# A change to a kernel

A Trainium2 kernel in raw Bass. Each change is traced through the code before it is run; then its result is given, and at the end why.

## The inputs

The reference program's inputs, by name, type and shape:

~~~text
x: float32 [8, 1024, 512]
cond_1024: float32 [8, 512]
L0_cond_Wqkv: float32 [512, 1536]
L0_cond_bqkv: float32 [1536]
L0_cond_Wproj: float32 [512, 512]
L0_cond_bproj: float32 [512]
L0_cond_W1: float32 [512, 2048]
L0_cond_b1: float32 [2048]
L0_cond_W2: float32 [2048, 512]
L0_cond_b2: float32 [512]
L0_cond_Wt: float32 [512, 3072]
L0_cond_bt: float32 [3072]
L0_cond_g1: float32 [512]
L0_cond_be1: float32 [512]
L0_cond_g2: float32 [512]
L0_cond_be2: float32 [512]
L1_cond_w_proj: float32 [1024, 512]
L1_cond_b_proj: float32 [1024]
L1_cond_rms_weight: float32 [512]
~~~

## The kernel

This version passes the check below. Parts that the changes do not touch are left out, as marked.

~~~python
import numpy as np
from contextlib import ExitStack
import concourse.bass as bass
from concourse import mybir
def build_block(nc, t, out):
    fp32 = mybir.dt.float32
    fp32r = mybir.dt.float32r
    ALU = mybir.AluOpType
    ACT = mybir.ActivationFunctionType
    AX = mybir.AxisListType
    B, L, D = t["x"].shape
    P = 128
    H, HD = 16, 32
# ... lines 14 to 16 left out
    CH = 512
    NCH = L // CH
    TT = CH // P
    NG = H * HD // P
    GH = P // HD
    KT = L // P
    LN_EPS, RMS_EPS, Q_EPS = 1e-5, 1e-6, 1e-5
    SCALE = float(HD) ** -0.5
    ROUND = 12582912.0
    NC = B * NCH
    RAW = 3 * D // 2
    WR = t["w_proj"].shape[0] // P
    BT, GAMMA, BETA, BQK, B1 = 0, (24, 32), (28, 36), 40, 48
    GATE1, GATE1_BIAS, GATE2, GATE2_BIAS, RMS_SCALE, RMS_SHIFT = range(6)
    PARTS = 3 * HD
    ROWS = PARTS + 2
    NU = B * NG * NCH
# ... lines 34 to 47 stand in the diff
    NPC = KM // HB
    TR, SIDE, MM = (0, 1), 2, (3, 4, 5, 6, 7)
    SMAX, ST, PV_BANK, DEN_BANK = (0, 1, 2), (3, 4, 5), 6, 7
    ACC, TR2, UP = (0, 1, 2, 3), (4, 5), (6, 7)
    whole = ExitStack()
    with whole:
        def sem(name):
            return whole.enter_context(nc.semaphore(name))
        def sems(name, n):
            return [sem(f"{name}{i}") for i in range(n)]
        ALIGN = 32
        holes = [[(nc.sbuf_base + ALIGN - 1) // ALIGN * ALIGN, nc.sbuf_top // ALIGN * ALIGN]]
        class Region:
            def __init__(self, top=False):
                self.spans, self.top = [], top
            def __call__(self, name, shape, dt=fp32):
# ... lines 64 to 72 left out
                self.spans.append((at, at + size))
                return nc.alloc_sbuf_tensor_at(name, shape, dt, offset=at)
            def close(self):
                cuts = sorted([list(x) for x in self.spans] + [x for x in holes if x[0] < x[1]])
                holes[:] = []
                for lo, hi in cuts:
                    if holes and holes[-1][1] == lo:
                        holes[-1][1] = hi
                    else:
                        holes.append([lo, hi])
# ... lines 83 to 93 left out
        h_full = [s1(f"h_full{i}", [P, CH]) for i in range(2)]
        hT = [(s1(f"hT_hi{i}", [P, KD, CH], fp32r), s1(f"hT_lo{i}", [P, KD, CH], fp32r))
              for i in range(2)]
        qk_out = [s1(f"qk_out{i}", [P, 2, CH], fp32r) for i in range(3)]
# ... lines 98 to 117 left out
        cq = sq("cq", [B, D])
        cq_tmp = sq("cq_tmp", [B, D])
        cqT = sq("cqT", [P, KD, B])
        small = sq("small", [P, 16])
        ones_sq = sq("ones_sq", [P, P])
        out_bias = sq("out_bias", [B, 3, D])
        emb = sq("emb", [B, 2, D])
        sq.close()
        early = Region(top=True)
        wproj_region = Region(top=True)
        k_stack = [early("k_stack0", [ROWS, GH, L], fp32r)]
        q_stack = [None, early("q_stack1", [ROWS, GH, CH], fp32r)]
        v_group = [early("v_group0", [P, KT, P])]
        q_stack[0] = early("q_stack0", [ROWS, GH, CH], fp32r)
        max_part = early("max_part", [P, N_MAX])
# ... lines 133 to 139 stand in the diff
        s2 = Region()
        project_region = Region(top=True)
# ... lines 142 to 149 stand in the diff
        gated = [project_region(f"gated{i}", [P, D]) for i in range(2)]
        gates = [s2("gates_other", [P, D]), project_region("gates_last", [P, D])]
        den_turned = project_region("den_turned", [P, CH])
        den_inv = project_region("den_inv", [P, CH // HD])
        weighted = [project_region(f"weighted{i}", [P, CH]) for i in range(2)]
        last = Region(top=True)
        gate1_bias = last("gate1_bias", [P, D])
        s2.close()
        early.close()
        s3 = Region()
        w_raw_region = Region(top=True)
        w_raw = [w_raw_region(f"w_raw{i}", [P, HB * D]) for i in range(3)]
        x1 = [last("x1_0", [P, TT, D])]
        xn_mlp = last("xn2", [P, TT, D])
        w1_hi, w1_lo, w2_hi, w2_lo = [], [], [], []
        def piece_buffers(count):
            for n in range(len(w1_hi), len(w1_hi) + count):
                w1_hi.append(s3(f"w1_hi{n}", [P, KD, HB * P], fp32r))
                w1_lo.append(s3(f"w1_lo{n}", [P, KD, HB * P], fp32r))
                w2_hi.append(s3(f"w2_hi{n}", [P, HB, D], fp32r))
                w2_lo.append(s3(f"w2_lo{n}", [P, HB, D], fp32r))
        piece_buffers(NPC // 2)
        h_hi = s3("h2_hi", [P, KD, CH], fp32r)
        h_lo = s3("h2_lo", [P, KD, CH], fp32r)
        g_full = [s3(f"g_full{i}", [P, CH]) for i in range(2)]
        work = [s3(f"work{i}", [P, CH]) for i in range(2)]
        g_parts = [s3(f"g_parts{i}", [P, 2, CH], fp32r) for i in range(3)]
# ... lines 177 to 185 left out
        x1.append(s3("x1_1", [P, TT, D]))
        y_out = [s3(f"y_out{i}", [P, D]) for i in range(2)]
        psum = whole.enter_context(nc.psum_tensor("psum", [P, 8, 512], fp32))
# ... lines 189 to 201 left out
        act_wprojhi, dve_wprojlo = sem("act_wprojhi"), sem("dve_wprojlo")
        a_cond, a_vec, a_bv, a_wtg = sem("a_cond"), sem("a_vec"), sem("a_bv"), sem("a_wt_gate")
        a_wt, a_wraw, a_x = sems("a_wt", 2), sems("a_wraw", KD), sems("a_x", 2)
        a_qk, a_v = sems("a_qk", 3), sems("a_v", 3)
        a_rowb, a_rows, a_wp, a_cq, a_ob = (sem("a_row_bias"), sem("a_rows"), sem("a_wp"),
                                            sem("a_cq"), sem("a_out_bias"))
        a_wproj = sem("a_wproj")
        pe_smax, dve_smax, dve_gather = sem("pe_smax"), sem("dve_smax"), sem("dve_gather")
        dve_neghi = sem("dve_neghi")
        pe_st, act_exp, pe_pv, act_weighted = (sem("pe_st"), sem("act_exp"), sem("pe_pv"),
                                               sem("act_weighted"))
        pool_sum, pe_den, dve_turned, dve_recip, dve_spread, dve_attn = (
            sem("pool_sum"), sem("pe_den"), sem("dve_turned"), sem("dve_recip"),
            sem("dve_spread"), sem("dve_attn"))
        act_ahi, pool_alo, pe_proj2, dve_gated = (sem("act_ahi"), sem("pool_alo"),
# ... lines 217 to 222 stand in the diff
        dve_norm2, act_sqrt2, dve_xn2 = sem("dve_norm2"), sem("act_sqrt2"), sem("dve_xn2")
        pe_tr2, dve_full2, act_h2, dve_lo2 = (sem("pe_tr2"), sem("dve_full2"), sem("act_h2"),
                                              sem("dve_lo2"))
        pe_up, act_g, act_ghi, dve_glo, pe_down = (sem("pe_up"), sem("act_g"), sem("act_ghi"),
                                                   sem("dve_glo"), sem("pe_down"))
        dve_y2, dve_x2, act_sq, dve_rms, act_rms = (sem("dve_y2"), sem("dve_x2"), sem("act_sq"),
                                                    sem("dve_rms"), sem("act_rms"))
        dve_out, pool_out, pool_bias = sem("dve_out"), sem("pool_out"), sem("pool_bias")
        def side_step(c, j):
# ... lines 232 to 239 stand in the diff
            sp.dma_start(cond[:, :], t["cond"]).then_inc(a_cond, 16)
            sp.dma_start(x_bufs[0][:, :, :], x_chunk(0)).then_inc(a_x[0], 16)
            for name, at, n in (("bt", 0, 24), ("g1", 24, 4), ("be1", 28, 4), ("g2", 32, 4),
                                ("be2", 36, 4), ("bqkv", 40, 8), ("b1", 48, KM)):
                sp.dma_start(vec_rows[at:at + n, :],
                             t[name][0:n * P].rearrange("(n p) -> n p", p=P)).then_inc(a_vec, 16)
            wt_view = t["Wt"].rearrange("(k p) n -> p k n", p=P)
            sp.dma_start(wt[0][:, :, 0:2 * D], wt_view[:, :, 0:2 * D]).then_inc(a_wt[0], 16)
            for k in range(KD):
                sp.dma_start(wqkv_raw[k][:, :],
                             t["Wqkv"][k * P:(k + 1) * P, 0:RAW]).then_inc(a_wraw[k], 16)
            for k in range(KD):
                sp.wait_ge(act_wsplit, k + 1)
                sp.wait_ge(pool_wsplit, k + 1)
                sp.dma_start(wqkv_raw[k][:, :],
# ... lines 255 to 261 left out
            for c in range(NC):
                b, half = divmod(c, NCH)
# ... lines 264 to 267 left out
                for j in range(2 * KD):
# ... lines 269 to 271 left out
                    sp.dma_start(
                        qk_dram[b, :, j * P:(j + 1) * P, half * CH:(half + 1) * CH]
# ... lines 274 to 278 left out
                for i in range(TT):
                    n = c * TT + i
                    at = half * CH + i * P
# ... lines 282 to 284 left out
        def x_chunk(c):
            b, half = divmod(c, NCH)
            return t["x"][b, half * CH:(half + 1) * CH, :].rearrange("(t p) d -> p t d", p=P)
# ... lines 288 to 312 left out
                sp.wait_ge(dve_rows, 7)
                sp.dma_start(rows_dram[4:6, :, :].rearrange("n b d -> b n d"),
                             emb[:, :, :]).then_inc(a_rows, 16)
        def sp_early_load(sp, j):
            if j == 0:
                sp.wait_ge(a_rows, 48)
                for i in range(3):
                    sp.wait_ge(a_qk[i], 16 * ((2 * 2 * KD + 2 - i) // 3))
                load_keys(sp, 0)
            elif j == 1:
                load_q(sp, 0)
            elif j == 2:
                load_q(sp, 1)
            elif j == 3:
                for i in range(3):
# ... lines 328 to 334 stand in the diff
            at = D + g * P
            for n, part in enumerate((0, 1, 0)):
                sp.dma_start(
                    k_stack[G % 2][n * HD:(n + 1) * HD, :, :].bitcast(fp32),
                    qk_dram[b, part, at:at + P, :].rearrange("(h d) t -> d h t", h=GH)
                ).then_inc(a_k[G % 2], 16)
        def load_values(sp, G):
            b, g = divmod(G, NG)
            sp.dma_start(v_group[G % 2][:, :, :],
                         v_dram[b, :, g * P:(g + 1) * P].rearrange("(k p) f -> p k f", p=P)
                         ).then_inc(a_vg[G % 2], 16)
        def load_q(sp, u):
            G, h = divmod(u, NCH)
            b, g = divmod(G, NG)
            for n, part in enumerate((0, 0, 1)):
                sp.dma_start(
                    q_stack[u % 3][n * HD:(n + 1) * HD, :, :].bitcast(fp32),
                    qk_dram[b, part, g * P:(g + 1) * P, h * CH:(h + 1) * CH]
                    .rearrange("(h d) t -> d h t", h=GH)).then_inc(a_q[u % 3], 16)
        def send_max(sp, u):
            sp.wait_ge(dve_neghi, u + 1)
            sp.wait_ge(dve_smax, ring_of_send(u) + 1)
            if u >= 3:
                sp.wait_ge(pe_st, (u - 2) * 32)
            for n, m in enumerate((negmax_hi, negmax_lo)):
                sp.dma_start(q_stack[u % 3][PARTS + n:PARTS + n + 1, :, :].bitcast(fp32),
                             m[:, :].bitcast(fp32)).then_inc(a_m[u % 3], 16)
# ... lines 362 to 368 stand in the diff
                if between:
                    between()
                pe.matmul(dst, lh, rh, start=n == 0, stop=False)
                pe.matmul(dst, lh, rl, start=False, stop=False)
                last = pe.matmul(dst, ll, rh, start=False, stop=n == len(terms) - 1)
            return last
        def pe_setup_part(pe):
            pe.wait_ge(act_silu, 1)
            pe.wait_ge(pool_const, 2)
            for k in range(KD):
                i = pe.transpose(psum[:, MM[0], k * B:(k + 1) * B], silu[:, k * P:(k + 1) * P],
                                 ident[0:B, 0:B])
            i.then_inc(pe_setup, 1)
            pe.wait_ge(a_vec, 7 * 16)
            pe.transpose(psum[:, MM[1], 0:64], vec_rows[:, :],
# ... lines 384 to 448 left out
        def pe_maximum(pe, at):
            u, n = divmod(at.n, N_MAX)
# ... lines 451 to 454 left out
            h, rest = divmod(n, TT * NCH)
            i, kh = divmod(rest, NCH)
# ... lines 457 to 461 left out
            pe.matmul(psum[:, SMAX[at.turn % 3], :], q_stack[u % 3][0:PARTS, h, i * P:(i + 1) * P],
                      k_stack[G % 2][0:PARTS, h, kh * CH:(kh + 1) * CH], start=True,
                      stop=True).then_inc(pe_smax, 1)
            at.turn += 1
        def pe_send_max(pe, at, u):
            pe.wait_ge(dve_smax, at.turn - 2)
            pe.wait_ge(dve_gather, u + 1)
            pe.transpose(psum[0:GH * TT, SMAX[at.turn % 3], 0:P], max_q[:, :],
                         ident[:, :]).then_inc(pe_smax, 1)
            at.turn += 1
        def pe_stage1(pe, at):
# ... lines 473 to 477 left out
            def early():
                if at.n < N_MAX + LEAD:
                    pe_maximum(pe, at)
            for c in range(NC):
# ... lines 482 to 486 left out
                for j in range(3 * KD):
# ... lines 488 to 509 left out
                    three_pass(pe, psum[:, MM[n % 5], :], terms,
                               early if last else None).then_inc(pe_proj1, 1)
                    if KD <= j < 2 * KD and not last:
                        pe_features(pe, c + 1, j - KD)
                    if j < 2 * KD:
                        pe_side_work(pe, side_step(c, j))
        def act_stage1(act):
            act.wait_ge(a_cond, 16)
            act.activation(silu[:, :], cond[:, :], ACT.Silu).then_inc(act_silu, 1)
            act_sqrt(act, 0)
            act_split_wqkv(act, 0)
            for f in range(KD):
                act_feature(act, 0, f)
            act_split_wqkv(act, 1)
            for c in range(NC):
                last = c == NC - 1
# ... lines 526 to 532 stand in the diff
                    act.wait_ge(pe_proj1, c * 12 + j + 1)
                    if n == 0:
                        act.wait_ge(dve_setup, 2)
                    if n >= 3:
                        act.wait_ge(a_qk[n % 3], 16 * (n // 3))
                    act.activation(qk_out[n % 3][:, 0, :], psum[:, MM[(c * 12 + j) % 5], :],
                                   ACT.Identity,
                                   bias=cols[:, BQK + j:BQK + j + 1]).then_inc(act_qk, 1)
                    if j == 1 and not last:
                        act_sqrt(act, c + 1)
                    if j >= KD and not last:
                        act_feature(act, c + 1, j - KD)
                    k = side_step(c, j)
                    if k is not None and 15 <= k <= 36 and k % 3 == 0:
                        r = k // 3 - 5
# ... lines 548 to 566 left out
        def dve_normalise(dve, c):
# ... lines 568 to 579 left out
            dve.tensor_scalar(inv_std[:, :], moments[:, :, 1], LN_EPS, None,
                              ALU.add).then_inc(dve_norm1, 1)
# ... lines 582 to 590 left out
        def dve_norm_vectors(dve, half):
# ... lines 592 to 599 left out
            dve.tensor_tensor(shift, view[:, 0, :, :], col(bt_at), ALU.add)
            dve.scalar_tensor_tensor(scale, view[:, 1, :, :], 1.0, col(bt_at + KD), ALU.add,
                                     ALU.add).then_inc(side_free, 1)
# ... lines 603 to 606 left out
            dve.tensor_tensor(shift, shift, tmp[:, :, :], ALU.add).then_inc(dve_ln, 1)
            dve.tensor_tensor(scale, scale, col(GAMMA[half]), ALU.mult).then_inc(dve_ln, 1)
        def dve_feature(dve, c, f):
# ... lines 610 to 617 left out
            dve.tensor_scalar(h_full[n % 2][:, :], psum[:, TR[n % 2], :],
                              ln_scale[:, 0, f, b:b + 1], ln_shift[:, 0, f, b:b + 1], ALU.mult,
                              ALU.add).then_inc(dve_full, 1)
# ... lines 621 to 628 left out
        def dve_side_work(dve, k):
            if k == 1:
                dve_norm_vectors(dve, 1)
            elif k in (2, 3):
# ... lines 633 to 637 left out
                dve.tensor_tensor(rows[:, 0, :], psum[0:B, SIDE, :], row_bias[:, 0, :],
                                  ALU.add).then_inc(side_free, 1)
# ... lines 640 to 642 left out
            elif k in (5, 6, 7, 8):
# ... lines 644 to 648 left out
                for r in (2 * (k - 5), 2 * (k - 5) + 1):
                    dve.tensor_reduce(small[:, 8 + r:9 + r], wp[:, r, :], axis=AX.X, op=ALU.add,
# ... lines 651 to 664 left out
            elif k is not None and 12 <= k <= 33 and k % 3 == 0:
# ... lines 666 to 669 left out
                dve.tensor_scalar(o[:, :], i, small[:, 2:3], ROUND, ALU.mult,
                                  ALU.add).then_inc(dve_side, 1)
# ... lines 672 to 680 left out
                dve.tensor_tensor(i, i, o[:, :], ALU.add).then_inc(dve_side, 1)
            elif k == 36:
# ... lines 683 to 696 left out
                dve.tensor_scalar(cq_tmp[:, :], cq[:, :], small[0:B, 7:8], ROUND, ALU.mult,
                                  ALU.add).then_inc(dve_side, 1)
# ... lines 699 to 708 left out
                dve.tensor_tensor(cq[:, :], cq[:, :], cq_tmp[:, :],
                                  ALU.add).then_inc(dve_side, 1)
# ... lines 711 to 714 left out
            elif k == 40:
                dve.wait_ge(a_ob, 48)
                for n in range(2):
                    dve.wait_ge(pe_side, 15 + n)
                    dve.tensor_tensor(emb[:, n, :], psum[0:B, SIDE, :], out_bias[:, n, :],
                                      ALU.add).then_inc(side_free, 1)
                dve.wait_ge(side_free, 16)
                dve.scalar_tensor_tensor(emb[:, 0, :], emb[:, 0, :], 1.0, out_bias[:, 2, :],
                                         ALU.add, ALU.mult).then_inc(dve_rows, 3)
        def dve_maximum(dve, at):
            u, n = divmod(at.n, N_MAX)
# ... lines 726 to 734 left out
            if n == N_MAX - 1:
# ... lines 736 to 741 left out
        def dve_send_max(dve, at, u):
# ... lines 743 to 746 left out
            dve.tensor_scalar(negmax_hi[:, :], psum[0:GH * TT, bank, 0:P], -1.0, None,
                              ALU.mult).then_inc(dve_neghi, 1)
            dve.wait_ge(dve_neghi, u + 1)
            dve.scalar_tensor_tensor(negmax_lo[:, :], psum[0:GH * TT, bank, 0:P], -1.0,
# ... lines 751 to 753 left out
        def dve_stage1(dve, at):
# ... lines 755 to 757 left out
            dve.wait_ge(pe_setup, 2)
            dve.tensor_copy(cols[:, :], psum[:, MM[1], 0:64]).then_inc(dve_setup, 1)
            dve_normalise(dve, 0)
            dve_norm_vectors(dve, 0)
            for f in range(KD):
                dve_feature(dve, 0, f)
                if f:
                    dve_feature_lo(dve, 0, f - 1)
            dve_feature_lo(dve, 0, KD - 1)
            def early(count):
                for _ in range(count):
                    if at.n < N_MAX + LEAD:
                        dve_maximum(dve, at)
            for c in range(NC):
                last = c == NC - 1
# ... lines 773 to 779 stand in the diff
                    n = c * 2 * KD + j
                    if last:
                        early(KD)
                    dve.wait_ge(act_qk, n + 1)
                    if n >= 3:
                        dve.wait_ge(a_qk[n % 3], 16 * (n // 3))
                    o = qk_out[n % 3]
                    dve.scalar_tensor_tensor(o[:, 1, :], psum[:, MM[(c * 12 + j) % 5], :],
                                             cols[:, BQK + j:BQK + j + 1],
                                             o[:, 0, :].bitcast(fp32), ALU.add,
                                             ALU.subtract).then_inc(dve_evict1, 1)
                    if j == 1 and not last:
                        dve_normalise(dve, c + 1)
                    if j >= KD and not last:
                        dve_feature(dve, c + 1, j - KD)
# ... lines 795 to 798 left out
                for i in range(TT):
                    n = c * TT + i
                    if last:
                        early(KD)
# ... lines 803 to 807 left out
                    dve.tensor_tensor(v_out[n % 3][:, :], psum[:, MM[(c * 12 + 8 + i) % 5], :],
                                      bv[:, :], ALU.add).then_inc(dve_evict1, 1)
# ... lines 810 to 831 left out
        def sp_attention(sp):
# ... lines 833 to 838 left out
            for u in range(NU):
                G, half = divmod(u, NCH)
# ... lines 841 to 856 left out
                for what in ORDER:
                    if what == "!" and u + 1 < NU:
                        send_max(sp, u + 1)
                    elif what == "V":
                        values += 1
                        if values == PV_LAG and half == 0 and G + 1 < NGRP:
                            if u:
                                sp.wait_ge(pe_pv, KT * u)
# ... lines 865 to 872 left out
        def store_gated(sp, n):
            b, i = divmod(n, KT)
# ... lines 875 to 877 left out
        def pe_score(pe, u, kt, h):
            G = u // NCH
            n = (u * KT + kt) * GH + h
            if kt == 0 and h == 0:
                pe.wait_ge(a_m[u % 3], 32 * (u // 3 + 1))
                pe.wait_ge(pool_ones, min(G, 1) + 1)
            if n >= 3:
                pe.wait_ge(act_exp, n - 2)
            pe.matmul(psum[:, ST[n % 3], :], k_stack[G % 2][0:ROWS, h, kt * P:(kt + 1) * P],
                      q_stack[u % 3][0:ROWS, h, :], start=True, stop=True).then_inc(pe_st, 1)
        def pe_values(pe, u, kt):
            G = u // NCH
            pe.wait_ge(act_exp, (u * KT + kt + 1) * GH)
            if kt == 0:
                pe.wait_ge(a_vg[G % 2], 16 * (G // 2 + 1))
                if u:
                    pe.wait_ge(act_weighted, u)
# ... lines 895 to 914 stand in the diff
            if m == 0:
                pe.wait_ge(act_ahi, n + 1)
                pe.wait_ge(pool_alo, n + 1)
                if n == 0:
                    pe.wait_ge(dve_wprojlo, 1)
            k, kind = divmod(m, 3)
            left, right = ((hi, wproj_hi), (hi, wproj_lo), (lo, wproj_hi))[kind]
            i = pe.matmul(psum[:, bank, :], left[:, k, :], right[:, k, :], start=m == 0,
                          stop=m == 3 * KD - 1)
            if m == 3 * KD - 1:
                i.then_inc(pe_proj2, 1)
        def pe_project(pe, n, bank):
            for m in range(3 * KD):
                pe_project_product(pe, n, bank, m)
        def pe_attention(pe, at):
            pe.wait_ge(dve_evict1, NC * 12)
            for u in range(NU):
                scores, values, dens, products = 0, 0, 0, 0
                for what in ORDER:
                    if what == "s":
                        pe_score(pe, u, *divmod(scores, GH))
# ... lines 936 to 940 left out
                    elif what == "V":
                        if values >= PV_LAG:
                            pe_values(pe, u, values - PV_LAG)
                        elif u:
                            pe_values(pe, u - 1, values - PV_LAG + KT)
                        values += 1
                    elif what == "D" and u:
                        pe_denominators(pe, u - 1, dens)
# ... lines 949 to 953 left out
                        products += 1
        def act_project(act, n):
            b, i = divmod(n, KT)
            if n < TAIL[1]:
                act.wait_ge(dve_attn, 8 * (b + 1) if n < TAIL[0] else NU - 1)
            elif i == KT // 2:
                act.wait_ge(dve_attn, NU)
            if n >= 2:
                act.wait_ge(pe_proj2, n - 1)
            act.activation(attn_hi[n % 2][:, :, :], attn[b % 2][:, :, i * P:(i + 1) * P],
                           ACT.Copy).then_inc(act_ahi, 1)
        def act_weigh(act, u):
            act.wait_ge(pe_pv, KT * (u + 1))
            if u >= 2:
# ... lines 968 to 976 stand in the diff
            for u in range(NU):
                tile = u - PROJ_LAG
                scores = 0
# ... lines 980 to 996 stand in the diff
                        act_weigh(act, u - 1)
# ... lines 998 to 1004 stand in the diff
        def dve_recip_columns(dve, u):
            dve.wait_ge(dve_turned, u + 1)
            if u:
                dve.wait_ge(dve_spread, u)
            dve.reciprocal(den_inv[:, :], den_turned[:, :].rearrange("p (n q) -> p n q", q=HD)
                           [:, :, 0]).then_inc(dve_recip, 1)
        def dve_spread_columns(dve, u):
            dve.wait_ge(dve_recip, u + 1)
            dve.transpose(psum[:, DEN_BANK, :].rearrange("p (n q) -> p n q", q=HD),
                          den_inv[:, :].unsqueeze(2).to_broadcast([P, CH // HD, HD])
                          ).then_inc(dve_spread, 1)
        def dve_normalise_attention(dve, u):
            G, half = divmod(u, NCH)
            b, g = divmod(G, NG)
# ... lines 1019 to 1023 left out
            dve.tensor_tensor(attn[b % 2][:, g, half * CH:(half + 1) * CH], weighted[u % 2][:, :],
                              psum[:, DEN_BANK, :], ALU.mult).then_inc(dve_attn, 1)
        def dve_gate(dve, n, bank):
            b = n // KT
            dve.wait_ge(pe_proj2, n + 1)
            if n % KT == 0:
# ... lines 1030 to 1034 left out
        def dve_attention(dve, at):
# ... lines 1036 to 1040 left out
            for u in range(NU):
                for what in ORDER:
# ... lines 1043 to 1046 left out
                    elif what == "g" and u - PROJ_LAG >= 1:
                        dve_gate(dve, u - PROJ_LAG - 1, DEN_BANK)
                    elif what == "t" and u:
                        dve_turn(dve, u - 1)
                    elif what == "r" and u:
                        dve_recip_columns(dve, u - 1)
                    elif what == "p" and u:
                        dve_spread_columns(dve, u - 1)
                    elif what == "n" and u:
                        dve_normalise_attention(dve, u - 1)
        def pool_project(pool, n):
            b, i = divmod(n, KT)
            pool.wait_ge(act_ahi, n + 1)
            if n >= 2:
                pool.wait_ge(pe_proj2, n - 1)
# ... lines 1062 to 1067 stand in the diff
            pool.wait_ge(dve_wprojlo, 1)
            for i in range(3):
                pool.wait_ge(a_qk[i], 16 * ((NC * 8 + 2 - i) // 3))
                pool.wait_ge(a_v[i], 16 * ((NC * 4 + 2 - i) // 3))
# ... lines 1072 to 1091 stand in the diff
        def tail_bank(n):
            return SMAX[(FIRST_TAIL + n - TAIL[0]) % 3]
        def weight_view(m):
            n, which = divmod(m, 2)
            raw = w_raw[m % 3]
            at = n * HB
            if which == 0:
                return (raw[:, :].rearrange("p (a b) -> p a b", a=KD),
                        t["W1"].rearrange("(k p) m -> p k m", p=P)[:, :, at * P:(at + HB) * P],
                        w1_hi[n], w1_lo[n])
            return (raw[:, :].rearrange("p (a b) -> p a b", a=HB),
                    t["W2"].rearrange("(k p) m -> p k m", p=P)[:, at:at + HB, :],
                    w2_hi[n], w2_lo[n])
        def load_weights(sp, m):
            view, src, _, _ = weight_view(m)
# ... lines 1107 to 1120 left out
        def load_x1(sp, c):
            b, half = divmod(c, NCH)
            sp.dma_start(x1[c % 2][:, :, :],
                         t["x"][b, half * CH:(half + 1) * CH, :]
                         .rearrange("(t p) d -> p t d", p=P)).then_inc(a_x1[c % 2], 16)
        def load_gated(sp, c):
            b, half = divmod(c, NCH)
            sp.dma_start(xn_mlp[:, :, :],
                         gated_dram[b, half * CH:(half + 1) * CH, :]
# ... lines 1130 to 1134 left out
            for n in range(4):
                sp.dma_start(rows3[:, n, :],
                             rows_dram[GATE2 + n, b].partition_broadcast(P)).then_inc(a_r3, 16)
        TAIL_SPLITS = 6
        def load_first_chunk(sp):
            sp.wait_ge(pe_pv, KT * (NU - 2))
            sp.wait_ge(pe_st, 32 * (NU - 2))
            sp.wait_ge(pe_smax, ring_of_send(NU - 3) + 1)
            for i in range(2):
                sp.wait_ge(a_gated[i], 16 * (TT // 2))
            load_x1(sp, 0)
            load_gated(sp, 0)
            load_gate1_bias(sp, 0)
            for m in range(3):
                load_weights(sp, m)
# ... lines 1150 to 1156 stand in the diff
            load_rows3(sp, 0)
            loaded = 3
            for n, tile in enumerate(TAIL[1:], 1):
                store_gated(sp, tile)
                if n in (3, 4, 6, 7, 8):
                    load_weights(sp, loaded)
                    loaded += 1
            return TAIL_SPLITS, loaded
        def pe_tail(pe):
            at = TAIL[0]
            for kt in range(KT - PV_LAG, KT):
                pe_values(pe, NU - 1, kt)
# ... lines 1169 to 1177 stand in the diff
                pe_project(pe, tile, tail_bank(tile))
                if n in (6, 7):
                    pe_transpose_h(pe, 0, (2 * n - 12, 2 * n - 11))
        def act_tail(act):
            act_project(act, TAIL[0])
# ... lines 1183 to 1189 stand in the diff
            act_weights(act, 1)
            act_project(act, TAIL[6])
            act_sqrt_mlp(act, 0)
            act_project(act, TAIL[7])
            act_weights(act, 2)
            act_project(act, TAIL[8])
            act_transpose_h(act, 0, (0, 1))
            act_weights(act, 3)
            act_transpose_h(act, 0, (2, 3))
            for m in range(4, TAIL_SPLITS):
                act_weights(act, m)
            return TAIL_SPLITS
        def dve_tail(dve):
            at = TAIL[0]
            dve_gate(dve, at - 1, DEN_BANK)
            dve_gate(dve, at, tail_bank(at))
            dve_gate(dve, at + 1, tail_bank(at + 1))
            dve_turn(dve, NU - 1)
# ... lines 1208 to 1214 stand in the diff
                if n == 3:
                    dve_normalise_mlp(dve, 0)
                if n in (6, 7):
                    dve_transpose_h(dve, 0, (2 * n - 12, 2 * n - 11))
        def pool_residual(pool, c):
            for k in range(4):
                pool_residual_part(pool, c, k)
        def pool_residual_part(pool, c, k):
            what, half = divmod(k, 2)
            at = slice(half * TT // 2, (half + 1) * TT // 2)
            o = x1[c % 2][:, at, :]
            if what == 0:
                pool.wait_ge(a_x1[c % 2], 16 * (c // 2 + 1))
                pool.wait_ge(a_g1b, 16 * (c // NCH + 1))
                pool.tensor_tensor(o, o,
                                   gate1_bias[:, :].unsqueeze(1).to_broadcast([P, TT // 2, D]),
                                   ALU.add).then_inc(pool_x1, 1)
            else:
                pool.wait_ge(a_gr, 16 * (c + 1))
                pool.wait_ge(pool_x1, 4 * c + half + 1)
# ... lines 1235 to 1244 stand in the diff
            pool_project(pool, TAIL[6])
            pool_weights(pool, 1)
            pool_project(pool, TAIL[7])
            pool_project(pool, TAIL[8])
            for m in range(2, TAIL_SPLITS):
                pool_weights(pool, m)
            return TAIL_SPLITS
        def sp_mlp(sp, done, loaded):
            for c in range(NC + 1):
                b, half = divmod(c, NCH)
                live = c < NC
                if live:
                    for i in range(KM):
                        if c == 0 and done < 2 * NPC:
                            if loaded < 2 * NPC:
# ... lines 1260 to 1264 left out
                        if i == 10 and c + 1 < NC:
                            if c == 0:
                                sp.wait_ge(act_w12, 2 * NPC)
                                sp.wait_ge(pool_w12, 2 * NPC)
                                for k in range(2):
                                    sp.wait_ge(a_gated[k], 16 * (B * KT // 2))
# ... lines 1271 to 1284 left out
        def store_y(sp, c, n):
            b, half = divmod(c, NCH)
            at = half * CH + n * P
# ... lines 1288 to 1290 left out
        def pe_transpose_h(pe, c, blocks):
            for f in blocks:
# ... lines 1293 to 1297 left out
                elif n == 0:
                    pe.wait_ge(act_exp, NU * 32)
# ... lines 1300 to 1303 left out
        def pe_up_tile(pe, c, i):
            piece, at = divmod(i, HB)
# ... lines 1306 to 1320 left out
        def pe_down_tile(pe, c, i):
            piece, at = divmod(i, HB)
# ... lines 1323 to 1328 left out
            for m in range(TT):
                cut = slice(m * P, (m + 1) * P)
                if i == 0:
                    if c:
                        pe.wait_ge(dve_y2, (c - 1) * TT + m + 1)
                    elif m == 0:
                        pe.wait_ge(dve_gated, B * KT)
# ... lines 1336 to 1386 left out
        def act_mlp(act, done):
            for c in range(NC + 1):
                if 0 < c < NC:
                    act_transpose_h(act, c, range(KD))
                if c < NC:
                    for i in range(KM):
                        if c == 0 and done < 2 * NPC:
                            if done == NPC:
                                act.wait_ge(dve_gated, B * KT)
                                act.wait_ge(pe_proj2, B * KT)
                                for k in range(2):
                                    act.wait_ge(a_gated[k], 16 * (B * KT // 2))
# ... lines 1399 to 1407 left out
        def dve_normalise_mlp(dve, c):
# ... lines 1409 to 1420 left out
            dve.tensor_scalar(inv_std2[:, :], moments2[:, :, 1], LN_EPS, None,
                              ALU.add).then_inc(dve_norm2, 1)
# ... lines 1423 to 1431 left out
        def dve_transpose_h(dve, c, blocks):
            b = c // NCH
            for f in blocks:
# ... lines 1435 to 1444 left out
                dve.tensor_scalar(work[f % 2][:, :], psum[:, TR2[n % 2], :],
                                  ln_scale[:, 1, f, b:b + 1], ln_shift[:, 1, f, b:b + 1],
                                  ALU.mult, ALU.add).then_inc(dve_full2, 1)
# ... lines 1448 to 1461 left out
        def dve_finish_first(dve, c):
            for n in range(TT):
# ... lines 1464 to 1477 left out
                dve.tensor_tensor(x1[c % 2][:, n, :], x1[c % 2][:, n, :], work[n % 2][:, :],
                                  ALU.add).then_inc(dve_x2, 1)
        def dve_finish_second(dve, c):
            dve.wait_ge(act_sq, (c + 1) * TT)
            dve.tensor_scalar(square_sum[:, :], square_sum[:, :], 1.0 / D, RMS_EPS, ALU.mult,
                              ALU.add).then_inc(dve_rms, 1)
# ... lines 1484 to 1516 left out
        def pool_finish_third(pool, c, n):
# ... lines 1518 to 1520 left out
            pool.tensor_tensor(y[:, :], y[:, :], rows3[:, 3, :], ALU.add).then_inc(pool_out, 1)
        def pool_mlp(pool, done):
            for c in range(NC + 1):
                if c < NC:
                    for i in range(KM):
                        if c == 0 and done < 2 * NPC:
                            if done == NPC:
                                pool.wait_ge(dve_gated, B * KT)
                                pool.wait_ge(pe_proj2, B * KT)
                                for k in range(2):
                                    pool.wait_ge(a_gated[k], 16 * (B * KT // 2))
# ... lines 1532 to 1537 left out
                        if i == 10:
                            pool.wait_ge(dve_xn2, c + 1)
                            pool.wait_ge(a_r3, 64 * (c // NCH + 1))
                            pool.tensor_tensor(
                                x1[c % 2][:, :, :], x1[c % 2][:, :, :],
                                rows3[:, 1, :].unsqueeze(1).to_broadcast([P, TT, D]),
                                ALU.add).then_inc(pool_bias, 1)
# ... lines 1545 to 1581 left out
def kernel(**inputs):
# ... lines 1583 to 1586 left out
    for name, a in inputs.items():
        short = _SHORT.get(name, name.replace("L0_cond_", "").replace("L1_cond_", ""))
# ... lines 1589 to 1597 left out
~~~

## The check

Each version is built for the chip and then run in the instruction-level simulator with its race detector on. The run must end, and the outputs must be finite and agree with the reference within bounds. A version can fail by a data race, a semaphore race, a deadlock, NaN or inf, wrong values, a read of memory that it has not written, or a refusal by the build. The simulator fills memory that was never written with NaN and refuses most reads of bytes that still belong to an earlier tile. The race detector takes semaphore waits and drains, with what follows from them, as order. Queue order serves between TensorE's matmuls and transposes, except in the row-tile case below; on another engine it does not order a compute instruction's write after an earlier compute instruction's read, whatever the distance. It also counts as data races, when nothing orders them, two engines on one PSUM bank and 32-partition quadrant, reads included; two matmuls from different row tiles of one tiling mode into one bank and quadrant; and two Pool instructions in which different Q7 cores both read or both write the same 16 partitions, the cores being counted from each operand's start partition. A wait on an engine's compute instruction covers its earlier compute instructions. Most reads of SBUF or PSUM bytes last written under another tensor's name are refused, padding included.

## Change 1, to the kernel above

~~~diff
--- before.py
+++ after.py
@@ -34,14 +34,14 @@
     NGRP = B * NG
     PER_B = NG * NCH
     N_MAX = GH * TT * NCH
-    ORDER = ("sgmsmsmsmDsmsmmssmasVDmssmsmmswDVtmrmmspssmVVV!n"
-             "VssmjmjmjjsjmsmssmjmjsmsjmjssmsmjsjmsmmjsssmmVV")
+    ORDER = ("smmssmswmVVmgsmssmmsVssmsamsmsmsVDmsmssmmsmsVm"
+             "smsmsmsmsDVVtrpVn!msjsmjmjmjssmjsjmmjjjmsmsjjmj")
     LAST = KT - 1
     SUMMED = KT - 2
-    AHEAD = 0
-    LEAD = N_MAX + AHEAD - ORDER.split("!")[0].count("m")
+    LEAD = N_MAX - ORDER.split("!")[0].count("m")
     PV_LAG = 2
-    RING = 6
+    ROUND_TILES = (0, 1, 4)
+    BEFORE = {0: 1, 1: 4, 4: 0}
     PROJ_LAG = PER_B + 1
     TAIL = list(range(NU - PROJ_LAG, B * KT))
     HB = 2
@@ -133,7 +133,7 @@
         max_q = early("max_q", [P, GH * TT])
         negmax_hi = early("negmax_hi", [GH * TT, P], fp32r)
         negmax_lo = early("negmax_lo", [GH * TT, P], fp32r)
-        prob_sum = [early("prob_sum0", [P, GH, CH])]
+        probs_round = [early("probs_round0", [P, GH, CH])]
         wproj_hi = wproj_region("wproj_hi", [P, KD, D], fp32r)
         wproj_lo = wproj_region("wproj_lo", [P, KD, D], fp32r)
         s1.close()
@@ -142,8 +142,9 @@
         k_stack.append(s2("k_stack1", [ROWS, GH, L], fp32r))
         q_stack.append(s2("q_stack2", [ROWS, GH, CH], fp32r))
         v_group.append(s2("v_group1", [P, KT, P]))
-        prob_sum.append(s2("prob_sum1", [P, GH, CH]))
-        probs = [s2(f"probs{i}", [P, GH, CH]) for i in range(RING)]
+        probs_round += [s2(f"probs_round{i}", [P, GH, CH]) for i in (1, 2)]
+        probs_own = {kt: s2(f"probs{kt}", [P, GH, CH]) for kt in range(KT)
+                     if kt not in ROUND_TILES}
         attn = [s2("attn_other", [P, NG, L]), project_region("attn_last", [P, NG, L])]
         attn_hi = [project_region(f"attn_hi{i}", [P, NG, P], fp32r) for i in range(2)]
         attn_lo = [project_region(f"attn_lo{i}", [P, NG, P], fp32r) for i in range(2)]
@@ -217,6 +218,7 @@
                                                   sem("pe_proj2"), sem("dve_gated"))
         a_k, a_q, a_m, a_vg = sems("a_k", 2), sems("a_q", 3), sems("a_m", 3), sems("a_vg", 2)
         a_gated, a_g = sems("a_gated", 2), sems("a_g", 2)
+        a_merge = sems("a_merge", 2)
         a_wr, act_w12, pool_w12 = sems("a_wr", 3), sem("act_w12"), sem("pool_w12")
         a_x1, a_g1b, a_r3, a_y = sems("a_x1", 2), sem("a_gate1_bias"), sem("a_rows3"), sems("a_y", 2)
         a_gr, pool_x1 = sem("a_gated_read"), sem("pool_x1")
@@ -232,8 +234,10 @@
             return None if j in (1, 2) else c * 6 + {0: 0}.get(j, j - 2)
         def piece_of(n):
             return (n + 1) * P > RAW
-        def slot(u, kt):
-            return (u * KT + kt) % RING
+        def probs(u, kt):
+            if kt in ROUND_TILES:
+                return probs_round[(u + ROUND_TILES.index(kt) + 1) % 3]
+            return probs_own[kt]
         def sums_done(u, kt):
             return (SUMMED - 1) * u + max(kt, 1)
         def sp_stage1(sp):
@@ -328,7 +332,7 @@
                     sp.wait_ge(a_v[i], 16 * ((2 * TT + 2 - i) // 3))
                 load_values(sp, 0)
             elif j == 4:
-                sp.dma_start(prob_sum[0][:, :, :],
+                sp.dma_start(probs_round[0][:, :, :],
                              t["Wproj"].rearrange("(k p) n -> p k n", p=P)).then_inc(a_wproj, 16)
         def load_keys(sp, G):
             b, g = divmod(G, NG)
@@ -362,7 +366,7 @@
         def ring_of_send(u):
             if u == 0:
                 return N_MAX
-            return min(N_MAX * (u + 1) + AHEAD, N_MAX * NU) + u
+            return N_MAX * (u + 1) + u
         def three_pass(pe, dst, terms, between=None):
             last = None
             for n, (lh, ll, rh, rl) in enumerate(terms):
@@ -526,7 +530,7 @@
                 if last:
                     act.wait_ge(a_wproj, 16)
                     act.wait_ge(side_free, 16)
-                    act.activation(wproj_hi[:, :, :], prob_sum[0][:, :, :],
+                    act.activation(wproj_hi[:, :, :], probs_round[0][:, :, :],
                                    ACT.Copy).then_inc(act_wprojhi, 1)
                 for j in range(2 * KD):
                     n = c * 2 * KD + j
@@ -773,7 +777,7 @@
                 if last:
                     dve.wait_ge(a_wproj, 16)
                     dve.wait_ge(act_wprojhi, 1)
-                    dve.tensor_tensor(wproj_lo[:, :, :], prob_sum[0][:, :, :],
+                    dve.tensor_tensor(wproj_lo[:, :, :], probs_round[0][:, :, :],
                                       wproj_hi[:, :, :].bitcast(fp32),
                                       ALU.subtract).then_inc(dve_wprojlo, 1)
                 for j in range(2 * KD):
@@ -895,20 +899,22 @@
             for h in range(GH):
                 i = pe.matmul(psum[h * HD:(h + 1) * HD, PV_BANK, :],
                               v_group[G % 2][:, kt, h * HD:(h + 1) * HD],
-                              probs[slot(u, kt)][:, h, :], start=kt == 0, stop=kt == LAST)
+                              probs(u, kt)[:, h, :], start=kt == 0, stop=kt == LAST)
             i.then_inc(pe_pv, 1)
         def pe_denominators(pe, u, n):
-            term = prob_sum[u % 2] if n == 2 else probs[slot(u, SUMMED + n)]
             if n == 0:
                 if u - PROJ_LAG >= 0:
                     pe.wait_ge(dve_gated, u - PROJ_LAG + 1)
                 elif u:
                     pe.wait_ge(dve_attn, u)
-            if n == 2:
                 pe.wait_ge(pool_sum, sums_done(u, SUMMED - 1))
+                term = probs(u, 0)
+            else:
+                pe.wait_ge(a_merge[u % 2], 16 * (u // 2 + 1))
+                term = probs(u, LAST)
             for h in range(GH):
                 i = pe.matmul(psum[h * HD:(h + 1) * HD, DEN_BANK, :], ones[:, :], term[:, h, :],
-                              start=n == 0, stop=n == 2)
+                              start=n == 0, stop=n == 1)
             i.then_inc(pe_den, 1)
         def pe_project_product(pe, n, bank, m):
             hi, lo = attn_hi[n % 2], attn_lo[n % 2]
@@ -968,9 +974,20 @@
                 act.wait_ge(dve_attn, u - 1)
             act.activation(weighted[u % 2][:, :], psum[:, PV_BANK, :],
                            ACT.Copy).then_inc(act_weighted, 1)
+        def act_wait_for_buffer(act, u, kt):
+            act.wait_ge(pe_pv, u * KT + kt + 1)
+            if kt == 0:
+                act.wait_ge(pe_den, 2 * u + 1)
+            elif kt < SUMMED:
+                act.wait_ge(pool_sum, sums_done(u, kt))
+            elif kt == SUMMED:
+                act.wait_ge(a_merge[u % 2], 16 * (u // 2 + 1))
+            else:
+                act.wait_ge(pe_den, 2 * u + 2)
         def act_attention(act):
             act.wait_ge(pe_proj1, NC * 12)
             act.wait_ge(dve_evict1, NC * 12)
+            act.wait_ge(dve_wprojlo, 1)
             for i in range(3):
                 act.wait_ge(a_qk[i], 16 * ((NC * 8 + 2 - i) // 3))
                 act.wait_ge(a_v[i], 16 * ((NC * 4 + 2 - i) // 3))
@@ -980,17 +997,11 @@
                 for what in ORDER:
                     if what == "s":
                         kt, h = divmod(scores, GH)
-                        k = u * KT + kt
-                        if h == 0 and k >= RING:
-                            pu, pk = divmod(k - RING, KT)
-                            act.wait_ge(pe_pv, k - RING + 1)
-                            if pk >= SUMMED:
-                                act.wait_ge(pe_den, 3 * pu + pk - SUMMED + 1)
-                            else:
-                                act.wait_ge(pool_sum, sums_done(pu, pk))
-                        n = k * GH + h
+                        if h == 0 and u:
+                            act_wait_for_buffer(act, u - 1, BEFORE.get(kt, kt))
+                        n = (u * KT + kt) * GH + h
                         act.wait_ge(pe_st, n + 1)
-                        act.activation(probs[slot(u, kt)][:, h, :], psum[:, ST[n % 3], :],
+                        act.activation(probs(u, kt)[:, h, :], psum[:, ST[n % 3], :],
                                        ACT.Exp, scale=SCALE).then_inc(act_exp, 1)
                         scores += 1
                     elif what == "w" and u:
@@ -998,7 +1009,7 @@
                     elif what == "a" and tile >= 0:
                         act_project(act, tile)
         def dve_turn(dve, u):
-            dve.wait_ge(pe_den, 3 * (u + 1))
+            dve.wait_ge(pe_den, 2 * (u + 1))
             if u:
                 dve.wait_ge(dve_recip, u)
             dve.transpose(den_turned[:, :], psum[:, DEN_BANK, :]).then_inc(dve_turned, 1)
@@ -1062,6 +1073,10 @@
             pool.tensor_tensor(attn_lo[n % 2][:, :, :], attn[b % 2][:, :, i * P:(i + 1) * P],
                                attn_hi[n % 2][:, :, :].bitcast(fp32),
                                ALU.subtract).then_inc(pool_alo, 1)
+        def pool_merge(pool, u):
+            pool.wait_ge(pe_pv, KT * (u + 1))
+            pool.dma_start(out=probs(u, LAST)[:, :, :], in_=probs(u, SUMMED)[:, :, :],
+                           accum_op=ALU.add).then_inc(a_merge[u % 2], 16)
         def pool_attention(pool):
             pool.wait_ge(pe_proj1, NC * 12)
             pool.wait_ge(dve_evict1, NC * 12)
@@ -1072,20 +1087,17 @@
             pool.memset(k_stack[1][PARTS:ROWS, :, :].bitcast(fp32), 1.0).then_inc(pool_ones, 1)
             pool.wait_ge(pool_ones, 2)
             for u in range(NU):
-                total = prob_sum[u % 2]
+                if u:
+                    pool_merge(pool, u - 1)
+                total = probs(u, 0)
                 for kt in range(1, SUMMED):
                     pool.wait_ge(act_exp, (u * KT + kt + 1) * GH)
                     if kt == 1:
-                        if u >= 2:
-                            pool.wait_ge(pe_den, 3 * (u - 1))
-                        pool.tensor_tensor(total[:, :, :], probs[slot(u, 0)][:, :, :],
-                                           probs[slot(u, 1)][:, :, :],
-                                           ALU.add).then_inc(pool_sum, 1)
+                        pool.wait_ge(pe_pv, u * KT + 1)
                     else:
                         pool.wait_ge(pool_sum, sums_done(u, kt - 1))
-                        pool.tensor_tensor(total[:, :, :], total[:, :, :],
-                                           probs[slot(u, kt)][:, :, :],
-                                           ALU.add).then_inc(pool_sum, 1)
+                    pool.tensor_tensor(total[:, :, :], total[:, :, :], probs(u, kt)[:, :, :],
+                                       ALU.add).then_inc(pool_sum, 1)
                     if kt == 1 and u - PROJ_LAG >= 0:
                         pool_project(pool, u - PROJ_LAG)
         FIRST_TAIL = ring_of_send(NU - 1) + 1
@@ -1150,7 +1162,7 @@
         def sp_tail(sp):
             store_gated(sp, TAIL[0] - 1)
             store_gated(sp, TAIL[0])
-            sp.wait_ge(pe_den, 3 * NU)
+            sp.wait_ge(pe_den, 2 * NU)
             sp.wait_ge(pool_sum, sums_done(NU - 1, SUMMED - 1))
             sp.wait_ge(act_weighted, NU)
             sp.wait_ge(dve_gated, TAIL[0] + 1)
@@ -1169,9 +1181,8 @@
             pe.wait_ge(dve_smax, FIRST_TAIL)
             pe_project(pe, at, tail_bank(at))
             pe_denominators(pe, NU - 1, 0)
+            pe_project(pe, at + 1, tail_bank(at + 1))
             pe_denominators(pe, NU - 1, 1)
-            pe_project(pe, at + 1, tail_bank(at + 1))
-            pe_denominators(pe, NU - 1, 2)
             for n, tile in enumerate(TAIL[2:], 2):
                 if n >= 3:
                     pe.wait_ge(dve_gated, tile - 2)
@@ -1183,7 +1194,7 @@
             act_weigh(act, NU - 1)
             for n in (1, 2, 3, 4):
                 act_project(act, TAIL[n])
-            act.wait_ge(pe_den, 3 * NU)
+            act.wait_ge(pe_den, 2 * NU)
             act.wait_ge(pool_sum, sums_done(NU - 1, SUMMED - 1))
             act_weights(act, 0)
             act_project(act, TAIL[5])
@@ -1208,7 +1219,7 @@
             dve_recip_columns(dve, NU - 1)
             dve_spread_columns(dve, NU - 1)
             dve_normalise_attention(dve, NU - 1)
-            dve.wait_ge(pe_den, 3 * NU)
+            dve.wait_ge(pe_den, 2 * NU)
             dve.wait_ge(pool_sum, sums_done(NU - 1, SUMMED - 1))
             for n, tile in enumerate(TAIL[2:], 2):
                 dve_gate(dve, tile, tail_bank(tile))
@@ -1235,10 +1246,11 @@
                 pool.tensor_tensor(o, o, xn_mlp[:, at, :], ALU.add).then_inc(pool_x1, 1)
         def pool_tail(pool):
             pool_project(pool, TAIL[0])
+            pool_merge(pool, NU - 1)
             for n in (1, 2, 3, 4):
                 pool_project(pool, TAIL[n])
                 pool_residual_part(pool, 0, n - 1)
-            pool.wait_ge(pe_den, 3 * NU)
+            pool.wait_ge(pe_den, 2 * NU)
             pool.wait_ge(act_weighted, NU)
             pool_project(pool, TAIL[5])
             pool_weights(pool, 0)
~~~

### Trace

1. The diff, in order.
- Constants: a new `ORDER`; `AHEAD` and `RING` go; `LEAD` loses `AHEAD`; `ROUND_TILES` and `BEFORE` arrive.
- Buffers: `prob_sum` (2) and `probs` (6) become `probs_round` (3) and `probs_own` (5). Semaphores `a_merge` (2) are added.
- `slot` becomes `probs(u, kt)`. The Wproj staging moves to `probs_round[0]`. `ring_of_send` loses `AHEAD`.
- `pe_denominators`: two terms instead of three, so `pe_den` counts 2 per unit.
- ACT: `act_wait_for_buffer`, plus a wait on `dve_wprojlo`. `dve_turn` waits for `2 * (u + 1)`.
- Pool: `pool_merge`, an accumulating DMA; the running sum is now in place in `probs(u, 0)`.
- Tails: `3 * NU` becomes `2 * NU`; the PE tail has two denominator calls; the Pool tail gets a merge.

2. Sizes follow from the code and the inputs: L = 1024 gives KT = 8 (`SUMMED` 6, `LAST` 7) and NCH = 2. GH = 4, TT = 4, N_MAX = 32. `x` is [8, 1024, 512], so B = 8, NU = 64, PROJ_LAG = 9, TAIL = 55..63.

3. Do the round buffers rotate correctly? (u,0) uses round (u+1)%3, (u,1) uses (u+2)%3, (u,4) uses u%3. The previous owner of (u,0) is (u-1,1), that of (u,1) is (u-1,4), and that of (u,4) is (u-1,0). `BEFORE = {0: 1, 1: 4, 4: 0}` names exactly those. For u = 0, tile 4 takes round 0, which held Wproj; `act.wait_ge(dve_wprojlo, 1)` closes that reuse.

4. Are all readers waited for before ACT overwrites? Each tile waits on `pe_pv`. Tiles 1 to 5 also wait on `pool_sum`, tile 0 on `pe_den` 2u+1, tile 6 on `a_merge`, tile 7 on `pe_den` 2u+2. These cover the Pool adds, the DMA source and the PE denominator reads.

5. Is the in-place sum safe? `total = probs(u, 0)` is written after `pe_pv >= u*8+1`, so the values matmul has read tile 0. Later adds wait on their predecessor's `pool_sum`. Closed.

6. Is the merge legal and ordered? An accumulating DMA must be issued from GpSimd, as the Trainium skill's DMA page says, and it is. `pe_pv >= 8*(u+1)` orders it after PE's read of tile 7 and, through PE's own wait, after the exponentials. PE then waits for `16 * (u // 2 + 1)`: u = 0 wants 16 on semaphore 0, u = 15 wants 128 on semaphore 1. Closed.

7. Space: eight [P, GH, CH] buffers before and eight after, one in `early` and seven in `s2` both times. The total does not grow. Round 0 sits last in `early`. The early tail loads of w_raw (12 KiB), x1 (8 KiB) and xn2 (8 KiB) fit the 28 KiB of `k_stack0`, `q_stack1` and `v_group0` from the top, so u = 63's tile 4 in round 0 is not under them. The loads in `sp_tail` wait for `pe_den` 128.

8. `ORDER` drives four engines, so its letters must match the loop counts. Line one in groups of ten:
- `smmssmswmV`: s 4, m 4, V 1
- `VmgsmssmmS` (the last letter is a plain s): s 4, m 4, V 1
- `Vssmsamsms`: s 5, m 3, V 1
- `msVDmsmssm`: s 4, m 4, V 1
- `msmsVm`: s 2, m 3, V 1

That is s 19, m 18, V 5. Line two:
- `smsmsmsmsD`: s 5, m 4
- `VVtrpVn!ms`: s 1, m 1, V 3
- `jsmjmjmjss`: s 3, m 3, j 4
- `mjsjmmjjjm`: s 1, m 4, j 5
- `smsjjmj`: s 2, m 2, j 3

That is s 12, m 14, V 3, j 12. Totals: m 32, V 8, D 2, j 12, and s 31. The lengths are 46 and 47, 93 in all, where 32+32+8+2+12 plus the eight of w, g, a, t, r, p, n, ! would be 94. The old string gives s 16 + 16 = 32 and length 95 with three D.

9. Can a missing s be made up? `pe_attention` resets `scores` to 0 per unit and calls `pe_score` only at "s"; ACT resets too. So tile 7, head 3 is never scored. Yet `pe_score` uses n = (u*8+kt)*4+h with `pe.wait_ge(act_exp, n - 2)`, and ACT uses `act.wait_ge(pe_st, n + 1)`.

10. Counts by unit.
- u = 0: PE issues n = 0..30, `pe_st` ends at 31; `act_exp` reaches 31.
- u = 1: PE issues n = 32..62. For n = 32 it needs `act_exp` 30, met. ACT for n = 32 needs `pe_st` 33, met once PE issued n = 33. `pe_values(0, 7)` needs `act_exp` 32, met after that. `pe_st` ends at 62.
- ACT's last score of u = 1 is n = 62 and needs `pe_st` 63. `pe_st` is 62, so `act_exp` stops at 61.
- u = 2: the first letter is s. PE has n = 64 and needs `act_exp` 62. It stands at 61.

PE waits for ACT and ACT waits for PE. Nobody else increments either semaphore. Even if this were slack, the tail's `pe_values(63, 7)` wants `act_exp` 2048 against at most 1984.

11. The rest of the order: 22 m's before "!" give LEAD = 10, and 10 + 22 = 32, so the send lands after the unit's maxima. D1 comes after 14 scores, before tile 4 needs it; D2 comes after 24, before tile 7. The merge needs only V1 and V2 of the next unit, before D2. These placements would not cycle.

12. Weighing: buffer rotation, merge, in-place sum and overlays are covered by waits. The one fault found is the score count of 31 in `ORDER`, which would stop PE and ACT at the start of unit 2 on every schedule. The remaining uncertainty lies in that letter count, since everything else points to a sound version. The forecast is a deadlock.

Verdict before the run: it deadlocks (chance of passing: 40 in 100).

### Result

The version read memory that it had not written, or went out of bounds.

~~~text
RuntimeError: Attempt to read data for sbuf tensor probs7_120 (id: 77) accessed memory that's potentially conflicting with
  - hT_hi0_61 (line 74, 
~~~

## Trying a fix

Steps 8 and 9 found it: 31 "s" letters leave tile 7, head 3 unscored. In unit 1, the exponential of n = 32 satisfies `pe_values(0, 7)`'s wait, so its read of `probs7_120` can meet stage 1's `hT_hi0_61` before step 10's deadlock. The message is cut after "line 74,".

~~~diff
--- before.py
+++ after.py
@@ -36,5 +36,5 @@
     N_MAX = GH * TT * NCH
     ORDER = ("smmssmswmVVmgsmssmmsVssmsamsmsmsVDmsmssmmsmsVm"
-             "smsmsmsmsDVVtrpVn!msjsmjmjmjssmjsjmmjjjmsmsjjmj")
+             "smsmsmsmsDVVtrpVn!msjsmjmjmjssmjsjmsmjjjmsmsjjmj")
     LAST = KT - 1
     SUMMED = KT - 2
~~~

The second line now holds 13 scores, so each unit issues 19 + 13 = 32 and writes head 3 of tile 7; `act_exp` can reach 2048. The letter stands after "!", so `LEAD` stays 10 and both denominator calls and all values keep their score counts, 24 before the second "D". No buffer is added. The first full run may still expose a fault in the merge, the tail or the left-out SP waits, but the printed waits appear closed. Chance of passing: 85 in 100.

The patched version passed the check.

The run confirms that one more "s" after "!" is enough: the patched version passes the check, though it was not run on a chip. The patch cures the fault, since head 3 of tile 7 is now written in every unit. It adds no wait and gives up no overlap or part of the change; the merge, rotation and in-place sum stay. One letter was the whole patch, so nothing in it is untested. No other printed place needs mending. Other positions for the letter were not tried.

## Why change 1 failed

The rule comes from the check: most reads of bytes last written under another tensor's name are refused. A wait on a count shows that enough exponentials have run, not that the one needed is among them. Before the change `ORDER` held 32 "s", KT * GH of them, so within each unit the count and the item agreed.

A chip would be harmed (not run): stale bytes enter the sums, and then PE and ACT stop on each other, already in unit 1.

The trace in hindsight. Step 8's count of 31 was right, and so was step 9's unscored head. Step 10 went wrong where it called the need of `pe_values(0, 7)` "met after that" and moved on without asking what the matmul reads. `probs(u, kt)[:, h, :]` runs over all four heads, so the unwritten quarter is read in unit 1, ahead of any deadlock.

Step 10 also put the deadlock in the wrong place, and the try repeated it as "step 10's deadlock". It let PE issue n = 32..62 in unit 1 and stopped it at n = 64, without following the "V" letters. The last "V" of unit 1 is `pe_values(1, 5)` and needs `act_exp` 56. Only 24 scores of the unit stand before it, so PE has issued up to n = 55 and `pe_st` is 31 + 24 = 55. ACT can finish n = 54 and no more, which leaves `act_exp` at 31 + 23 = 54. PE and ACT would stop there, so neither `pe_st` 62 nor `act_exp` 61 is reached. Step 11 set the two "D" letters against the scores but not the "V" letters. With 32 scores per unit the same "V" finds `pe_st` and `act_exp` at 56 and goes on.

Step 6 closed the merge with PE's wait "after the exponentials". With 31 scores that threshold is reached by a later unit's exponential. Step 4 listed readers against overwrites and never checked that each read had its writer.

Step 12 ranked the hang first and placed it at the start of unit 2, as step 10 had. A 40 per cent chance of passing contradicted a stop said to occur "on every schedule".

To carry over. When a schedule string that drives several engines is rewritten, count each letter against its loop bound. If one is short, follow the first reader of the skipped item, since a cumulative semaphore can be satisfied by a later item before any deadlock forms.
